# Re-ordering of the SBUF allocations: small tensors grouped, pads added

A Trainium2 kernel in raw Bass, reviewed for correctness before it was run.

## The reference

~~~python
import numpy as np
import jax
import jax.numpy as jnp
def _softmax(x, axis=-1):
    return jax.nn.softmax(x, axis=axis)
def _gelu(x):
    return jax.nn.gelu(x, approximate=True)
def _silu(x):
    return jax.nn.silu(x)
def _sigmoid(x):
    return jax.nn.sigmoid(x)
def _layernorm(x, axis=-1, eps=1e-05):
    m = jnp.mean(x, axis=axis, keepdims=True)
    v = jnp.var(x, axis=axis, keepdims=True)
    return (x - m) / jnp.sqrt(v + eps)
def _scatter_add(tgt, idx, src, axis=0):
    return tgt.at[idx].add(src)
def _segment_sum(src, seg, n):
    return jax.ops.segment_sum(src, seg, n)
kernel_name = 'mk_seq_postln_d1_jaxref_r4_426656'
def setup_inputs(seed: int=0):
    np.random.seed(seed)
    _w = jnp.asarray
    def _L0_attn_setup():
        import jax, jax.numpy as jnp
        import numpy as np
        from jax import lax
        H = 16
        MB = 16
        LR = 1.0
        ROPE_BASE = 10000.0
        LN_EPS = 1e-05
        def _rotate_half(u):
            u1, u2 = jnp.split(u, 2, axis=-1)
            return jnp.concatenate([-u2, u1], axis=-1)
        key = jax.random.key(seed)
        ks = jax.random.split(key, 4)
        B, S, D = (4, 1024, 512)
        x = jax.random.normal(ks[0], (B, S, D), dtype=jnp.float32)
        scale = 1.0 / np.sqrt(D)
        Wk = jax.random.normal(ks[1], (D, D), dtype=jnp.float32) * scale
        Wv = jax.random.normal(ks[2], (D, D), dtype=jnp.float32) * scale
        Wo = jax.random.normal(ks[3], (D, D), dtype=jnp.float32) * scale
        ln_gamma = jnp.ones((D,), dtype=jnp.float32)
        ln_beta = jnp.zeros((D,), dtype=jnp.float32)
        return {'x': x, 'Wk': Wk, 'Wv': Wv, 'Wo': Wo, 'ln_gamma': ln_gamma, 'ln_beta': ln_beta}
    _L0_attn_in = _L0_attn_setup()
    def _L0_ffn_setup():
        import jax, jax.numpy as jnp
        import numpy as np
        H = 512
        E = 8
        TOPK = 2
        I_MOE = 256
        I_SH = 1024
        def _silu_and_mul(gu):
            g, u = jnp.split(gu, 2, axis=-1)
            return jax.nn.silu(g) * u
        key = jax.random.key(seed)
        ks = jax.random.split(key, 6)
        s = lambda *sh: 1.0 / np.sqrt(sh[-2])
        hidden_states = jax.random.normal(ks[0], (2, 256, H), dtype=jnp.float32)
        w_gate = jax.random.normal(ks[1], (H, E), dtype=jnp.float32) * (1.0 / np.sqrt(H))
        w_gate_up = jax.random.normal(ks[2], (E, H, 2 * I_MOE), dtype=jnp.float32) * (1.0 / np.sqrt(H))
        w_down = jax.random.normal(ks[3], (E, I_MOE, H), dtype=jnp.float32) * (1.0 / np.sqrt(I_MOE))
        w_sh_gate_up = jax.random.normal(ks[4], (H, 2 * I_SH), dtype=jnp.float32) * (1.0 / np.sqrt(H))
        w_sh_down = jax.random.normal(ks[5], (I_SH, H), dtype=jnp.float32) * (1.0 / np.sqrt(I_SH))
        return {'hidden_states': hidden_states, 'w_gate': w_gate, 'w_gate_up': w_gate_up, 'w_down': w_down, 'w_sh_gate_up': w_sh_gate_up, 'w_sh_down': w_sh_down}
    _L0_ffn_in = _L0_ffn_setup()
    _d = {'L0_attn_x': _L0_attn_in['x'], 'L0_attn_Wk': _L0_attn_in['Wk'], 'L0_attn_Wv': _L0_attn_in['Wv'], 'L0_attn_Wo': _L0_attn_in['Wo'], 'L0_attn_ln_gamma': _L0_attn_in['ln_gamma'], 'L0_attn_ln_beta': _L0_attn_in['ln_beta'], 'L0_ffn_w_gate': _L0_ffn_in['w_gate'], 'L0_ffn_w_gate_up': _L0_ffn_in['w_gate_up'], 'L0_ffn_w_down': _L0_ffn_in['w_down'], 'L0_ffn_w_sh_gate_up': _L0_ffn_in['w_sh_gate_up'], 'L0_ffn_w_sh_down': _L0_ffn_in['w_sh_down']}
    _x0 = _d['L0_attn_x']
    _d['L0_attn_x'] = jax.random.normal(jax.random.fold_in(jax.random.key(seed), 1), (4, 512, 512), dtype=_x0.dtype)
    del _x0
    return _d
def reference(L0_attn_x, L0_attn_Wk, L0_attn_Wv, L0_attn_Wo, L0_attn_ln_gamma, L0_attn_ln_beta, L0_ffn_w_gate, L0_ffn_w_gate_up, L0_ffn_w_down, L0_ffn_w_sh_gate_up, L0_ffn_w_sh_down):
    def _L0_attn_ref(x, Wk, Wv, Wo, ln_gamma, ln_beta):
        import jax, jax.numpy as jnp
        import numpy as np
        from jax import lax
        H = 16
        MB = 16
        LR = 1.0
        ROPE_BASE = 10000.0
        LN_EPS = 1e-05
        def _rotate_half(u):
            u1, u2 = jnp.split(u, 2, axis=-1)
            return jnp.concatenate([-u2, u1], axis=-1)
        B, S, Dm = x.shape
        Dh = Dm // H
        k = (x @ Wk.T).reshape(B, S, H, Dh).transpose(0, 2, 1, 3)
        v = (x @ Wv.T).reshape(B, S, H, Dh).transpose(0, 2, 1, 3)
        inv_freq = 1.0 / ROPE_BASE ** (jnp.arange(0, Dh, 2, dtype=jnp.float32) / Dh)
        t = jnp.arange(S, dtype=jnp.float32)
        freqs = t[:, None] * inv_freq[None, :]
        emb = jnp.concatenate([freqs, freqs], axis=-1)
        cos, sin = (jnp.cos(emb), jnp.sin(emb))
        k = k * cos + _rotate_half(k) * sin
        nmb = S // MB
        k_c = k.reshape(B, H, nmb, MB, Dh).transpose(2, 0, 1, 3, 4)
        v_c = v.reshape(B, H, nmb, MB, Dh).transpose(2, 0, 1, 3, 4)
        W0 = jnp.broadcast_to(jnp.eye(Dh, dtype=x.dtype), (B, H, Dh, Dh))
        inv_n = 2.0 / (MB * Dh)
        def step(W, kv):
            kc, vc = kv
            z = jnp.einsum('bhsd,bhde->bhse', kc, W)
            grad = jnp.einsum('bhsd,bhse->bhde', kc, (z - vc) * inv_n)
            return (W - LR * grad, z)
        _, zs = lax.scan(step, W0, (k_c, v_c))
        out = zs.transpose(1, 2, 0, 3, 4).reshape(B, H, S, Dh)
        out = out.transpose(0, 2, 1, 3).reshape(B, S, Dm)
        mu = jnp.mean(out, axis=-1, keepdims=True)
        var = jnp.var(out, axis=-1, keepdims=True)
        out = (out - mu) * lax.rsqrt(var + LN_EPS) * ln_gamma + ln_beta
        return out @ Wo.T
    def _L0_ffn_ref(hidden_states, w_gate, w_gate_up, w_down, w_sh_gate_up, w_sh_down):
        import jax, jax.numpy as jnp
        import numpy as np
        H = 512
        E = 8
        TOPK = 2
        I_MOE = 256
        I_SH = 1024
        def _silu_and_mul(gu):
            g, u = jnp.split(gu, 2, axis=-1)
            return jax.nn.silu(g) * u
        orig_shape = hidden_states.shape
        x = hidden_states.reshape(-1, orig_shape[-1])
        router_logits = x @ w_gate
        probs = jax.nn.softmax(router_logits, axis=-1)
        topk_w, topk_ids = jax.lax.top_k(probs, TOPK)
        topk_w = topk_w / jnp.sum(topk_w, axis=-1, keepdims=True)
        combine = jnp.sum(topk_w[..., None] * jax.nn.one_hot(topk_ids, E, dtype=x.dtype), axis=1)
        gu = jnp.einsum('th,ehf->etf', x, w_gate_up)
        act = _silu_and_mul(gu)
        eo = jnp.einsum('eti,eih->eth', act, w_down)
        routed = jnp.einsum('te,eth->th', combine, eo)
        shared = _silu_and_mul(x @ w_sh_gate_up) @ w_sh_down
        return (routed + shared).reshape(orig_shape)
    x = L0_attn_x
    x = _layernorm(x + _L0_attn_ref(x, L0_attn_Wk, L0_attn_Wv, L0_attn_Wo, L0_attn_ln_gamma, L0_attn_ln_beta), axis=-1)
    x = _layernorm(x + _L0_ffn_ref(x, L0_ffn_w_gate, L0_ffn_w_gate_up, L0_ffn_w_down, L0_ffn_w_sh_gate_up, L0_ffn_w_sh_down), axis=-1)
    return x
_drawn_inputs = setup_inputs
def setup_inputs(seed=0):
    import zlib
    import numpy as np
    out = dict(_drawn_inputs(seed))
    spreads = {'L0_attn_ln_gamma': (1.0, 0.2), 'L0_attn_ln_beta': (0.0, 0.1)}
    factors = {}
    for name, (base, spread) in spreads.items():
        noise = np.random.default_rng([zlib.crc32(name.encode()), seed]).standard_normal(out[name].shape)
        drawn = base * np.exp(spread * noise) if base else spread * noise
        out[name] = jnp.asarray(drawn.astype(out[name].dtype))
    for name, factor in factors.items():
        out[name] = (out[name] * factor).astype(out[name].dtype)
    return out
~~~

## The kernel before

This version passed the check below.

Parts that the change does not touch are left out, as marked.

~~~python
from contextlib import ExitStack
import numpy as np
import concourse.bass as bass
from concourse import mybir
F32 = mybir.dt.float32
F32R = mybir.dt.float32r
ALU = mybir.AluOpType
ACT = mybir.ActivationFunctionType
AX = mybir.AxisListType.X
NT = 16
NB = 4
EPS = 1e-5
RT = 23
FULL = 16
SLOTS = FULL * 256 + (RT - FULL) * 128
COLS = SLOTS // 128
ORDER = [0, 1, 16, 2, 3, 17, 4, 5, 18, 6, 7, 19, 8, 9, 20, 10, 11, 21, 12, 13, 22, 14, 15]
HALVES = (2, 1, 2, 0, 2, 1, 1, 0, 2, 1, 1, 0, 2, 1, 0, 0)
WARM = 14
SCAN, DRAIN = (2.6, 1.3, 1.9, 0.6), 2.3
CHAIN, DOWN, TURN = 1.3, 1.3, 0.4
class Queue:
    def __init__(self, sem):
        self.sem, self.count, self.items, self.seen = sem, 0, [], {}
    def wait(self, *tokens):
        for t in tokens:
            if t is None:
                continue
            sem, value = t
            if self.seen.get(id(sem), 0) < value:
                self.seen[id(sem)] = value
                self.items.append(("w", sem, value))
    def op(self, fn, *tokens, inc=True):
        self.wait(*tokens)
        self.items.append(("i", fn, self.sem if inc else None, 1))
        if inc:
            self.count += 1
            return (self.sem, self.count)
        return None
    def dma(self, out, in_, stream, *tokens):
        self.wait(*tokens)
        stream.count += 16
        self.items.append(("i", lambda e: e.dma_start(out, in_), stream.sem, 16))
        return (stream.sem, stream.count)
    def play(self, eng):
        for it in self.items:
            if it[0] == "w":
                eng.wait_ge(it[1], it[2])
            else:
                ins = it[1](eng)
                if it[2] is not None:
                    ins.then_inc(it[2], it[3])
class Stream:
    def __init__(self, sem):
        self.sem, self.count = sem, 0
def program(nc, xT, xtok, wkT, wvT, woT, gam, bet, wg, wgu, wd, wsgu, wsd, cosd, sind, maskd, negid, identd, lowd, constd, upd, out):
    ctx = ExitStack()
    with ctx:
        def sem(name):
            return ctx.enter_context(nc.semaphore(name))
        def sb(stack, name, shape, dt=F32):
            return stack.enter_context(nc.sbuf_tensor(name, [128] + shape, dt))
        PE, DV, AC, PO, SP = (Queue(sem(n)) for n in ("s_pe", "s_dve", "s_act", "s_pool", "s_sp"))
        bank = [ctx.enter_context(nc.psum_tensor(f"bank{i}", [128, 512], F32)) for i in range(8)]
        x1 = sb(ctx, "x1", [NT, 512])
        ident = sb(ctx, "ident", [128])
        RAW = sb(ctx, "RAW", [2, 4096])
        GH = sb(ctx, "GH", [2, 4, 512], F32R)
        GL = sb(ctx, "GL", [2, 4, 512], F32R)
        xh = sb(ctx, "xh", [4, 512], F32R)
        xl = sb(ctx, "xl", [4, 512], F32R)
        logits = sb(ctx, "logits", [NT, 8])
        comb = sb(ctx, "comb", [NT, 8])
        low = sb(ctx, "low", [8, 8])
        mhalf = sb(ctx, "mhalf", [1])
        st = sb(ctx, "st", [4, 6])
        mv = sb(ctx, "mv", [4, 2])
        rstd = sb(ctx, "rstd", [4, 2])
        d_const = Stream(sem("d_const"))
        x1d = nc.dram_tensor("x1d", (2048, 512), F32, kind="Internal").ap()
        yd = nc.dram_tensor("yd", (SLOTS, 512), F32, kind="Internal").ap()
        d_x1d = [Stream(sem(f"d_x1d{k}")) for k in range(NB)]
        items = [("sh", n) for n in range(4)] + [("ex", j) for j in ORDER] + [("sh", n) for n in range(4)]
        eid = ctx.enter_context(nc.sbuf_tensor("eid", [128, RT], mybir.dt.int32))
        d_raw = [Stream(sem("d_raw0")), Stream(sem("d_raw1"))]
        gloaded, dloaded, gdone_, ddone_, gused, dused = {}, {}, {}, {}, {}, {}
        d_rawd = [Stream(sem("d_rawd0")), Stream(sem("d_rawd1"))]
        eid_tok = [None]
        graw = RAW[:, :, 0:2048].rearrange("p a (k n) -> p a k n", k=4)
        draw = RAW[:, :, 2048:3072].rearrange("p a (k n) -> p a k n", k=2)
        DH = xh[:].rearrange("p (a k) n -> p a k n", a=2)
        DL = xl[:].rearrange("p (a k) n -> p a k n", a=2)
        def chunked(ap):
            return ap.rearrange("(k p) n -> p k n", p=128)
        def rawp(w):
            return w % 2 if w > 1 else 0
        def load_g(w, dst, s):
            n = items[w][1]
            SP.dma(dst[:, :, 0:256], chunked(wsgu[:, n * 256:n * 256 + 256]), s)
            gloaded[w] = SP.dma(dst[:, :, 256:512], chunked(wsgu[:, 1024 + n * 256:1280 + n * 256]), s)
        def load_d(w):
            n, p = items[w][1], rawp(w)
            dloaded[w] = SP.dma(draw[:, p, :, :], chunked(wsd[n * 256:n * 256 + 256, :]), d_rawd[p])
        which = {}
        def load_gate(w):
            kind, n = items[w]
            p = rawp(w)
            SP.wait(*(scan_done[3] if w == 3 else gdone_[{2: 1}.get(w, w - 2)]))
            if kind == "sh":
                load_g(w, graw[:, p, :, :], d_raw[p])
            else:
                SP.wait(eid_tok[0])
                s = d_raw[p]
                s.count += 16
                def gate(e):
                    which[w] = e.value_load(eid[0:1, n:n + 1], min_val=0, max_val=7)
                    return e.dma_start(graw[:, p, :, :], wgu[bass.ds(which[w], 1), :, :].rearrange("a (k p) n -> p (a k) n", p=128))
                SP.items.append(("i", gate, s.sem, 16))
                gloaded[w] = (s.sem, s.count)
        def load_down(w):
            kind, n = items[w]
            p = rawp(w)
            SP.wait(*(scan_done[3] if w == 3 else ddone_[{2: 1}.get(w, w - 2)]))
            if kind == "sh":
                load_d(w)
            else:
                sd = d_rawd[p]
                sd.count += 16
                SP.items.append(("i", lambda e: e.dma_start(draw[:, p, :, :], wd[bass.ds(which[w], 1), :, :].rearrange("a (k p) n -> p (a k) n", p=128)),
                                 sd.sem, 16))
                dloaded[w] = (sd.sem, sd.count)
        def load(w):
            load_gate(w)
            load_down(w)
        def split_g(w, ks=(0, 2)):
            p = w % 2
            f = (gused[w - 2],) if w >= 2 else (a_last[w],)
            out = gdone_.get(w, ())
            for k in ks:
                out += split(GH[:, p, k:k + 2, :], GL[:, p, k:k + 2, :], graw[:, rawp(w), k:k + 2, :], gloaded[w], free=f, rest=PO if w < 2 else DV)
            gdone_[w] = out
        def halves_of(w, k):
            return gdone_[w][0:2] if k < 2 else gdone_[w][2:4]
        def split_d(w):
            p = w % 2
            f = (dused[w - 2],) if w >= 2 else (a_last[1],)
            a = AC.op(lambda e: e.activation(DH[:, p, :, :], draw[:, rawp(w), :, :], ACT.Copy), dloaded[w], *f)
            b = PO.op(lambda e: e.tensor_tensor(DL[:, p, :, :], draw[:, rawp(w), :, :], DH[:, p, :, :].bitcast(F32), ALU.subtract), a, dloaded[w], *f)
            ddone_[w] = (a, b)
        a_last = {}
        def high_g0(k):
            return AC.op(lambda e: e.activation(GH[:, 0, k:k + 2, :], xr[:, k:k + 2, :], ACT.Copy), gloaded[0], a_last[0])
        def low_g0(k, a):
            b = DV.op(lambda e: e.tensor_tensor(GL[:, 0, k:k + 2, :], xr[:, k:k + 2, :], GH[:, 0, k:k + 2, :].bitcast(F32), ALU.subtract),
                      a, gloaded[0], a_last[0])
            gdone_[0] = gdone_.get(0, ()) + (a, b)
        def split(hi, lo, src, *tokens, free=(), rest=DV):
            a = AC.op(lambda e: e.activation(hi, src, ACT.Copy), *tokens, *free)
            b = rest.op(lambda e: e.tensor_tensor(lo, src, hi.bitcast(F32), ALU.subtract), a, *tokens, *free)
            return a, b
        pa = ExitStack()
        size = {"late": 0, "first": 0}
        def part(stack, key, name, shape, dt=F32):
            size[key] += int(np.prod(shape))
            return sb(stack, name, shape, dt)
        WH, WL = GH, GL
        KK = RAW[:].rearrange("p a (b n) -> p a b n", b=2)
        vst1 = part(pa, "late", "vst1", [8, 256])
        r = part(pa, "late", "r", [2, 2, 512])
        OH = part(pa, "late", "OH", [4, 512], F32R)
        OL = part(pa, "late", "OL", [4, 512], F32R)
        mask = part(pa, "late", "mask", [64])
        za = part(pa, "late", "za", [2, 256])
        zst = part(pa, "late", "zst", [4, 2, 2, 32])
        zT = part(pa, "late", "zT", [512])
        W = [part(pa, "late", "WA", [256]), part(pa, "late", "WB", [256])]
        colsum = part(pa, "late", "colsum", [512])
        onesr = part(pa, "late", "onesr", [128], F32R)
        oh = part(pa, "late", "oh", [4, 128], F32R)
        ol = part(pa, "late", "ol", [4, 128], F32R)
        bias = part(pa, "late", "bias", [512])
        x1f = part(pa, "late", "x1f", [4, 128])
        wgs = part(pa, "late", "wgs", [4, 8])
        vst0 = sb(pa, "vst0", [8, 256])
        vst = (vst0, vst1)
        xr = sb(pa, "xr", [4, 512])
        kS = sb(pa, "kS", [512])
        shuf = sb(pa, "shuf", [512])
        t1 = sb(pa, "t1", [512])
        cosT = sb(pa, "cosT", [512])
        sinT = sb(pa, "sinT", [512])
        negi = sb(pa, "negi", [256])
        gams = sb(pa, "gams", [4])
        bets = sb(pa, "bets", [4])
        pa.close()
        XH1 = part(ctx, "first", "XH1", [4, 512], F32R)
        XL1 = part(ctx, "first", "XL1", [4, 512], F32R)
        xg = part(ctx, "first", "xg", [2, 2, 512])
        RH = part(ctx, "first", "RH", [2, 4, 256], F32R)
        RL = part(ctx, "first", "RL", [2, 4, 256], F32R)
        cst = part(ctx, "first", "cst", [16 + 2 * RT + NT + 128])
        onec = part(ctx, "first", "onec", [2, NT, COLS + 1], F32R)
        slo = part(ctx, "first", "slo", [2, NT])
        shi = part(ctx, "first", "shi", [2, NT])
        ups = part(ctx, "first", "ups", [256])
        pr, ex, sel, c0, c1, tot, pre = (part(ctx, "first", n, [NT, 8]) for n in ("pr", "ex", "sel", "c0", "c1", "tot", "pre"))
        cmp_ = part(ctx, "first", "cmp", [NT, 64])
        red = part(ctx, "first", "red", [3, NT])
        ce = sb(ctx, "ce", [4, 2, 8])
        many = sb(ctx, "many", [2])
        tile2 = sb(ctx, "tile2", [2, RT])
        base2 = sb(ctx, "base2", [3, 8])
        WW = sb(ctx, "WW", [2, NT])
        SI = ctx.enter_context(nc.sbuf_tensor("SI", [128, 2, NT], mybir.dt.uint32))
        SB = ctx.enter_context(nc.sbuf_tensor("SB", [128, 2, 2, NT], mybir.dt.uint32))
        idxu = ctx.enter_context(nc.sbuf_tensor("idxu", [128, COLS + 1], mybir.dt.uint32))
        if size["late"] > size["first"]:
            sb(ctx, "pad", [size["late"] - size["first"]])
        ah = sb(ctx, "ah", [2, 2, 512], F32R)
        al = sb(ctx, "al", [2, 2, 512], F32R)
        XH0 = sb(ctx, "XH0", [4, 512], F32R)
        XL0 = sb(ctx, "XL0", [4, 512], F32R)
        XH, XL = (XH0, XH1), (XL0, XL1)
        sg = sb(ctx, "sg", [2, 512])
        d_x, d_wo, d_c2 = (Stream(sem(n)) for n in ("d_x", "d_wo", "d_c2"))
        d_xk = [Stream(sem(f"d_xk{k}")) for k in range(4)]
        d_wkk = [Stream(sem(f"d_wk{k}")) for k in range(4)]
        d_wvk = [Stream(sem(f"d_wv{k}")) for k in range(4)]
        d_g0 = Stream(sem("d_g0"))
        d_xt = [Stream(sem("d_xt0")), Stream(sem("d_xt1"))]
        stage = KK[:, 1, :, :]
        t_ones0 = DV.op(lambda e: e.memset(colsum[:], 1.0))
        for n in range(WARM):
            PE.op(lambda e: e.matmul(bank[7][:, 0:128], colsum[:, 0:128], colsum[:, 0:128], start=True, stop=True), t_ones0, inc=False)
        t_x, t_wk, t_wv = [], [], []
        d_wk0 = Stream(sem("d_wk0b"))
        for k in range(4):
            t_x.append(SP.dma(xr[:, k, :], xT[128 * k:128 * k + 128, 0:512], d_xk[k]))
            if k == 0:
                t_wk.append(SP.dma(stage[:, 0, 0:256], wkT[0:128, 0:256], d_wkk[0]))
                t_wk0 = SP.dma(stage[:, 0, 256:512], wkT[0:128, 256:512], d_wk0)
            else:
                t_wk.append(SP.dma(stage[:, 0, 512 * k:512 * k + 512], wkT[128 * k:128 * k + 128, :], d_wkk[k]))
        for k in range(4):
            t_wv.append(SP.dma(stage[:, 1, 512 * k:512 * k + 512], wvT[128 * k:128 * k + 128, :], d_wvk[k]))
        d_rope = Stream(sem("d_rope"))
        SP.dma(cosT[:], cosd, d_rope)
        t_rope = SP.dma(sinT[:], sind, d_rope)
        t_ident = SP.dma(ident[:], identd, d_const)
        for dst, src in ((mask, maskd), (negi, negid), (gams, gam), (bets, bet),
                         (low[:].rearrange("p a b -> p (a b)"), lowd), (wgs, chunked(wg))):
            t_c2 = SP.dma(dst[:] if dst in (mask, negi, gams, bets, wgs) else dst, src, d_c2)
        wor = x1[:, 12:16, :]
        t_wo = SP.dma(wor, chunked(woT), d_wo)
        t_mh = PO.op(lambda e: e.memset(mhalf[:], -0.5))
        xs, ws = {}, {}
        for k in range(4):
            xs[0, k] = split(xh[:, k, :], xl[:, k, :], xr[:, k, :], t_x[k])
            if k == 0:
                ws[0, 0] = split(WH[:, 0, 0, 0:256], WL[:, 0, 0, 0:256], stage[:, 0, 0:256], t_wk[0])
                ws0b = split(WH[:, 0, 0, 256:512], WL[:, 0, 0, 256:512], stage[:, 0, 256:512], t_wk0)
            else:
                ws[0, k] = split(WH[:, 0, k, :], WL[:, 0, k, :], stage[:, 0, 512 * k:512 * k + 512], t_wk[k])
        for k in range(4):
            ws[1, k] = split(WH[:, 1, k, :], WL[:, 1, k, :], stage[:, 1, 512 * k:512 * k + 512], t_wv[k], rest=PO)
        t_stage_free = ws[1, 3][1]
        t_ones = AC.op(lambda e: e.activation(onesr[:], colsum[:, 0:128], ACT.Copy), t_ones0)
        t_bias, t_wos = [None], []
        wob, sums = (KK[:, 1, m, :].rearrange("p (k n) -> p k n", k=4) for m in range(2))
        t_sum = {}
        def wo_scale():
            t_wob.extend([AC.op(lambda e, k=k: e.activation(wob[:, k, :], wor[:, k, :], ACT.Copy, scale=bets[:, k:k + 1]), t_wo, t_c2, t_stage_free)
                          for k in range(4)])
            for k in (0, 1):
                wo_gamma(k)
        def wo_gamma(k):
            t_wosc[k] = AC.op(lambda e: e.activation(wor[:, k, :], wor[:, k, :], ACT.Copy, scale=gams[:, k:k + 1]), t_wob[k], t_c2)
        t_wob = []
        t_wosc = {}
        def wo_sum(key, src, tok, at):
            a = PO.op(lambda e: e.tensor_tensor(sums[:, at, :], src[:, 0, :], src[:, 1, :], ALU.add), tok[0], tok[1])
            b = PO.op(lambda e: e.tensor_tensor(sums[:, at + 1, :], src[:, 2, :], src[:, 3, :], ALU.add), tok[2], tok[3])
            t_sum[key] = PO.op(lambda e: e.tensor_tensor(sums[:, at, :], sums[:, at, :], sums[:, at + 1, :], ALU.add), a, b)
        def wo_bias():
            t = PE.op(lambda e: e.matmul(bank[7][:], onesr[:].bitcast(F32), sums[:, 0, :], start=True, stop=True),
                      t_ones, t_sum["bias"], *free[7])
            t_bias[0] = AC.op(lambda e: e.activation(bias[:], bank[7][:], ACT.Copy), t)
            free[7] = (t_bias[0],)
        def wo_means():
            t = PE.op(lambda e: e.matmul(bank[7][:], onesr[:].bitcast(F32), sums[:, 2, :], start=True, stop=True),
                      t_ones, t_sum["mean"], *free[7])
            t_cs[0] = AC.op(lambda e: e.activation(colsum[:], bank[7][:], ACT.Copy, scale=1.0 / 512), t)
            free[7] = (t_cs[0],)
        def wo_centre(k):
            t_wosc[k] = DV.op(lambda e: e.tensor_tensor(wor[:, k, :], wor[:, k, :], colsum[:], ALU.subtract), t_cs[0], t_wosc[k])
        def wo_high(k):
            t_woh[k] = AC.op(lambda e: e.activation(OH[:, k, :], wor[:, k, :], ACT.Copy), t_wosc[k])
        def wo_low(k):
            b = DV.op(lambda e: e.tensor_tensor(OL[:, k, :], wor[:, k, :], OH[:, k, :].bitcast(F32), ALU.subtract), t_woh[k])
            t_wos.extend((t_woh[k], b))
        t_woh = {}
        free = {i: () for i in range(8)}
        scan_done = {}
        def products(q, u, b, ks=range(4)):
            j, hg = u % 2, u // 2
            for k in ks:
                for n, (wt, xx) in enumerate(((WH, xh), (WH, xl), (WL, xh))):
                    t = PE.op(lambda e, k=k, wt=wt, xx=xx, n=n: e.matmul(
                        bank[b][:], wt[:, j, k, hg * 128:hg * 128 + 128], xx[:, k, :], start=(k == 0 and n == 0), stop=(k == 3 and n == 2)),
                        *free[b], (ws0b if (j, k) == (0, 0) and hg > 1 else ws[j, k])[n == 2], xs[q, k][n == 1], inc=(k == 3 and n == 2))
            return t
        def arrange(q, u, b, t):
            j, hg, par = u % 2, u // 2, q % 2
            kT = KK[:, par, 0, hg * 512:hg * 512 + 512]
            kst = KK[:, par, 1, hg * 512:hg * 512 + 512]
            def gone():
                return (t_bias[0], t_cs[0]) if q == 1 else scan_done.get(q - 2, ())
            if j == 0:
                kb, shb, tb_, f = rope_bufs[hg % 2 if q == 0 else 0]
                a = AC.op(lambda e: e.activation(kb, bank[b][:], ACT.Copy), t, *f)
                free[b] = (a,)
                def v4(ap):
                    return ap.rearrange("p (n b s) -> p n b s", n=8, b=4)
                def tab(ap):
                    v = ap[:, q * 128:q * 128 + 128].rearrange("p (n s) -> p n s", n=8)
                    return v.unsqueeze(2).to_broadcast([128, 8, 4, 16])
                p = PO.op(lambda e: e.tensor_tensor(v4(tb_), v4(kb), tab(cosT), ALU.mult), a, t_rope, *f)
                def rest():
                    s = DV.op(lambda e: e.stream_shuffle(shb, kb, [(i + 16) % 32 for i in range(32)]), a, *f)
                    s2 = (DV if q == 0 and hg < 2 else PO).op(lambda e: e.tensor_tensor(v4(shb), v4(shb), tab(sinT), ALU.mult), s, t_rope)
                    return lambda: rest2(s2)
                def rest2(s2):
                    s3 = DV.op(lambda e: e.tensor_tensor(kT, shb, tb_, ALU.add), s2, p, t_stage_free, *gone())
                    f[:] = [s3]
                    ready[q].append(s3)
                    return (lambda: rest3(s3)) if q == 0 else rest3(s3)
                def rest3(s3):
                    kready[q].append(DV.op(lambda e: e.transpose(kst, kT), s3, *gone()))
            else:
                vv = vst[par][:, :, 64 * hg:64 * hg + 64]
                def rest():
                    s = DV.op(lambda e: e.transpose(vv, bank[b][:].rearrange("p (n x) -> p n x", n=8)), t, *gone())
                    free[b] = (s,)
                    vready[q].append(s)
            return rest
        rope_bufs = [(kS[:], shuf[:], t1[:], []),
                     (zT[:], za[:].rearrange("p a b -> p (a b)"), x1f[:].rearrange("p a b -> p (a b)"), [])]
        last_proj = [None]
        ready, kready, vready = ({q: [] for q in range(NB + 1)} for _ in range(3))
        t_cs = [None]
        tu = {}
        def first(j, ks):
            for k in ks:
                for u in range(j, 8, 2):
                    tu[u] = products(0, u, 4 * j + u // 2, [k])
        first(0, range(4))
        first(1, range(3))
        a0, a2 = (arrange(0, u, u // 2, tu[u]) for u in (0, 2))
        a0 = a0()
        a2 = a2()
        a0 = a0()
        a4 = arrange(0, 4, 2, tu[4])
        a2 = a2()
        a6 = arrange(0, 6, 3, tu[6])
        a0()
        a4 = a4()
        a6 = a6()
        a2()
        a4 = a4()
        a6 = a6()
        wo_scale()
        wtok = [None, None]
        rtok = [None, None]
        ztok = [None, None]
        for h in (0, 1):
            t = PE.op(lambda e, h=h: e.matmul(bank[2 + h][:, 0:256], ident[:], negi[:], start=True, stop=False, skip_group_check=True),
                      t_ident, t_c2, *free[2 + h])
            wtok[h] = AC.op(lambda e, h=h: e.activation(W[h][:], bank[2 + h][:, 0:256], ACT.Copy, scale=-1.0 / 256), t)
        for k in (2, 3):
            wo_gamma(k)
        first(1, [3])
        a4()
        a6()
        for u in (1, 3, 5, 7):
# ... lines 385 to 398 left out
        def scan_r(n, h):
# ... lines 400 to 405 left out
            for b in range(2):
                rtok[h] = AC.op(lambda e, b=b: e.activation(r4[:, :, b, :], r4[:, :, b, :], ACT.Copy, scale=mask[:, 32 * b:32 * b + 1]), s, t_c2)
            rdone[n, h] = rtok[h]
        rdone = {}
# ... lines 410 to 426 left out
        def norm_stats(src, tok, slot):
            a = DV.op(lambda e: e.bn_stats(st[:, slot, :], src), tok, mvfree.get(slot))
            b = DV.op(lambda e: e.bn_aggr(mv[:, slot, :], st[:, slot, :]), a)
            c = PO.op(lambda e: e.tensor_scalar(rstd[:, slot, 0:1], mv[:, slot, 1:2], EPS, None, ALU.add), b)
            return PO.op(lambda e: e.tensor_tensor(rstd[:, slot, 1:2], rstd[:, slot, 0:1], mhalf[:], ALU.pow), c, t_mh)
        def out_rows(i):
            par = (i // 4) % 2
# ... lines 434 to 449 left out
        def t_one(i):
            b = 6
            for g in range(4):
                t = PE.op(lambda e, g=g: e.transpose(bank[b][:, g * 128:g * 128 + 128], zT[:, g * 128:g * 128 + 128], ident[:]),
                          state["zT"], *free[b], inc=(g == 3))
            state["T1"] = t
# ... lines 456 to 476 left out
        def stats_two(i):
            a = DV.op(lambda e: e.scalar_tensor_tensor(out=x1[:, i, :], in0=bank[7][:], scalar=rstd[:, 0, 1:2], in1=x1[:, i, :],
                                                       op0=ALU.mult, op1=ALU.add), state["WO"], state["n1"], state["xb", i])
            free[7] = (a,)
            n2 = norm_stats(x1[:, i, :], a, 1)
            state["n2"] = PO.op(lambda e: e.tensor_scalar(mv[:, 1, 1:2], mv[:, 1, 0:1], rstd[:, 1, 1:2], -1.0, ALU.mult, ALU.mult), n2)
        def norm_two(i):
            state["x1"] = AC.op(lambda e: e.activation(x1[:, i, :], x1[:, i, :], ACT.Identity, bias=mv[:, 1, 1:2], scale=rstd[:, 1, 1:2]),
                                state["n2"])
            mvfree[1] = state["x1"]
# ... lines 487 to 489 left out
        def t_three(i):
            b = 7
            for g in range(4):
                t = PE.op(lambda e, g=g: e.transpose(bank[b][:, g * 128:g * 128 + 128], x1[:, i, g * 128:g * 128 + 128], ident[:]),
                          x1done[i], *free[b], inc=(g == 3))
            a = AC.op(lambda e: e.activation(x1f[:].rearrange("p a b -> p (a b)"), bank[b][:], ACT.Copy), t, state.get("R"))
            free[b] = (a,)
            state["x1f"] = a
        def router(i):
# ... lines 499 to 502 left out
            state["R"] = t
            state["lg"] = AC.op(lambda e: e.activation(logits[:, i, :], bank[b][:, 0:8], ACT.Copy), t)
            free[b] = (state["lg"],)
        early = []
        xfree = [None, None]
        xtok_ = {}
        def turn_x(i, base=4):
            b, h, c = base + i % 2, (i // 4) % 2, (i % 4) * 128
            for g in range(4):
                t = PE.op(lambda e, g=g: e.transpose(bank[b][:, g * 128:g * 128 + 128], x1[:, i, g * 128:g * 128 + 128], ident[:]),
                          x1done[i], *free[b], inc=(g == 3))
            free[b] = split(XH[h][:, :, c:c + 128], XL[h][:, :, c:c + 128], bank[b][:].rearrange("p (a b) -> p a b", a=4), t, free=(xfree[h], *(ready[3] if i < 4 else ()), *(scan_done[3] if h and i < 8 else ())))
# ... lines 515 to 583 left out
        STAGES = [(3, False, fetch_x), (3, False, out_rows), (4, False, zt), (5, True, t_one), (5, False, hi_z), (6, False, residual),
# ... lines 585 to 591 left out
        def slot(n):
# ... lines 593 to 612 left out
            if n == 41:
                AC.op(lambda e: e.activation(rstd[:, 3, 0:1], mhalf[:], ACT.Silu), t_mh)
            if q + 1 < NB:
                for _ in range(HALVES[loc]):
# ... lines 617 to 691 left out
        LAST = 4 * NT - 4 + STAGES[-1][0]
        FILL = {n: SCAN[n % 4] for n in range(48, 64)}
# ... lines 694 to 726 left out
        def routing():
            a = DV.op(lambda e: e.tensor_reduce(red[:, 0, :], logits[:], AX, ALU.max))
            a = DV.op(lambda e: e.tensor_tensor(pr[:], logits[:], bc(red[:, 0, :]), ALU.subtract), a)
            a = AC.op(lambda e: e.activation(ex[:], pr[:], ACT.Exp), a)
            yield 0
# ... lines 732 to 738 left out
            yield 0
            lw = low[:].rearrange("p a b -> p (a b)").unsqueeze(1).to_broadcast([128, NT, 64])
            b = DV.op(lambda e: e.tensor_tensor(cmp_[:], cmp_[:], lw, ALU.mult), b)
            yield 0
# ... lines 743 to 753 left out
            c = DV.op(lambda e: e.reciprocal(red[:, 1, :], red[:, 0, :]), c)
            c = DV.op(lambda e: e.tensor_tensor(comb[:], pr[:], bc(red[:, 1, :]), ALU.mult), c)
            yield 1
            tp = PE.op(lambda e: e.matmul(bank[6][:, 0:128], ups[:, 0:128], sel[:].rearrange("p t e -> p (t e)"), start=True, stop=True), s, t_c3, *free[6])
# ... lines 758 to 784 left out
            yield 0
            v2 = v[:, 128:128 + 16 * RT].rearrange("p (k a b) -> p k a b", k=2, b=8)
            y = DV.op(lambda e: e.tensor_scalar(ce[:, 3, 1, :], ce[:, up, 1, :], many[:, 1:2], None, ALU.add), x, c)
            for k, (ends_, of) in enumerate(((ce[:, up, 0, :], c), (ce[:, 3, 1, :], y))):
                z = DV.op(lambda e, k=k, ends_=ends_: e.tensor_tensor(v2[:, k, :, :], ends_.unsqueeze(1).to_broadcast([128, RT, 8]),
                                                                  cst[:, 16 + k * RT:16 + (k + 1) * RT].unsqueeze(2).to_broadcast([128, RT, 8]), ALU.is_le), of)
            z = DV.op(lambda e: e.tensor_reduce(tile2[:].rearrange("p k a -> p (k a)"), v[:, 128:128 + 16 * RT].rearrange("p (c b) -> p c b", b=8), AX, ALU.add), z)
            g = DV.op(lambda e: e.tensor_scalar(v[:, 0:RT], tile2[:, 0, :], 8.0, None, ALU.is_ge), z)
            z = DV.op(lambda e: e.tensor_scalar(tile2[:, 1, :], tile2[:, 1, :], -8.0, None, ALU.add), z)
            z = DV.op(lambda e: e.tensor_tensor(tile2[:, 1, :], tile2[:, 1, :], v[:, 0:RT], ALU.mult), z, g)
            z = DV.op(lambda e: e.tensor_tensor(tile2[:, 0, :], tile2[:, 0, :], tile2[:, 1, :], ALU.add), z)
            z = DV.op(lambda e: e.tensor_scalar(eid[:], tile2[:, 0, :], 7.0, None, ALU.min), z)
            eid_tok[0] = z
            yield 0
# ... lines 799 to 819 left out
            for j, mm, tm in ((0, ex, m0), (1, sel, m1)):
                a = DV.op(lambda e, mm=mm: e.tensor_tensor(pr[:], incl[:], mm[:], ALU.mult), x, tm, b)
                a = DV.op(lambda e, j=j: e.tensor_reduce(red[:, j, :], pr[:], AX, ALU.add), a)
                a = DV.op(lambda e, j=j: e.tensor_copy(SI[:, j, :], red[:, j, :]), a)
                b = DV.op(lambda e, mm=mm: e.tensor_tensor(pr[:], comb[:], mm[:], ALU.mult), a)
                b = DV.op(lambda e, j=j: e.tensor_reduce(WW[:, j, :], pr[:], AX, ALU.add), b)
            wtoks["SI"], wtoks["WW"] = a, b
# ... lines 827 to 830 left out
            c = DV.op(lambda e: e.tensor_copy(shi[:], SB[:, 1, :, :]), c)
            iota = cst[:, 16 + 2 * RT + NT:16 + 2 * RT + NT + 128]
            oc = onec[:].rearrange("p j t c -> p (j t) c")
            ids = cst[:, 16 + 2 * RT:16 + 2 * RT + NT].unsqueeze(2).to_broadcast([128, NT, COLS + 1])
            c = DV.op(lambda e: e.tensor_tensor(oc, iota[:, 0:COLS + 1].unsqueeze(1).to_broadcast([128, 2 * NT, COLS + 1]),
                                                shi[:].rearrange("p j t -> p (j t)").unsqueeze(2).to_broadcast([128, 2 * NT, COLS + 1]), ALU.is_equal), c, t_c3)
# ... lines 837 to 893 left out
        def turn_r(j):
            p = j % 2
            toks = []
            for h in range(strips(j)[1]):
                b = 4 + h
                for g in range(4):
                    t = PE.op(lambda e, g=g, h=h, b=b: e.transpose(bank[b][:, g * 128:g * 128 + 128], xg[:, p, h, g * 128:g * 128 + 128], ident[:]),
                              gtok[j], *free[b], inc=(g == 3))
                free[b] = split(RH[:, p, :, h * 128:h * 128 + 128], RL[:, p, :, h * 128:h * 128 + 128],
                                bank[b][:].rearrange("p (a b) -> p a b", a=4), t, free=(rfree[p],))
                toks += list(free[b])
            xgfree[p] = t
            if j + 2 < RT:
                gather(j + 2)
            rdone_[j] = toks
# ... lines 909 to 946 left out
        def turn_s(j, m):
            w, p = 4 + j, j % 2
            for g in range(2):
                t = PE.op(lambda e, g=g: e.transpose(bank[2][:, g * 128:g * 128 + 128], sg[:, 0, g * 128:g * 128 + 128], ident[:]),
                          m, *free[2], inc=(g == 1))
            sgfree[0] = t
# ... lines 953 to 983 left out
        split_d(4)
        for j in range(RT + 1):
            if j < RT:
                load_down(j + 6)
                if j + 1 < RT:
                    turn_r(j + 1)
                turn = None
# ... lines 991 to 999 left out
            if turn is not None:
                turn_s(j, turn)
                turn = None
            if j < RT:
                split_d(j + 5)
        t_y = tuple((s.sem, s.count) for s in d_yy)
# ... lines 1006 to 1025 left out
        def finish(i):
            s = i % 4
            t = norm_stats(x1[:, i, :], acc_tok[i], s)
            m = PO.op(lambda e: e.tensor_scalar(mv[:, s, 1:2], mv[:, s, 0:1], rstd[:, s, 1:2], -1.0, ALU.mult, ALU.mult), t)
            def scale():
                f = AC.op(lambda e: e.activation(x1[:, i, :], x1[:, i, :], ACT.Identity, bias=mv[:, s, 1:2], scale=rstd[:, s, 1:2]), m)
                mvfree[s] = f
                last_out[0] = SP.dma(out[i * 128:i * 128 + 128, :], x1[:, i, :], d_out, f)
# ... lines 1034 to 1040 left out
        fetch(1)
        base = 4 + RT
        seq = [(base + n, q) for n, q in ((0, 2), (0, 3), (1, 2), (1, 3), (2, 2), (3, 2), (2, 3), (3, 3))]
        jobs = {1: (join, 0), 2: (join, 4), 3: (finish, 0), 4: (join, 8), 5: (join, 12), 6: (finish, 4), 7: (finish, 8)}
# ... lines 1045 to 1065 left out
        SP.wait(last_out[0])
        block = ctx.enter_context(nc.Block())
        @block.sync
        def _(eng):
# ... lines 1070 to 1082 left out
def constants():
# ... lines 1084 to 1089 left out
    rows = np.arange(128)
    mask = ((rows[:, None] % 32) // 16 == np.arange(64)[None, :] // 32).astype(np.float32)
    negi = np.float32(-256.0) * (rows[:, None] % 32 == np.arange(256)[None, :] % 32).astype(np.float32)
    low = np.tile((np.arange(8)[None, :] < np.arange(8)[:, None]).astype(np.float32).reshape(1, 64), (128, 1))
    return {"cos": np.tile(cos, (4, 1)), "sin": np.tile(sin, (4, 1)), "mask": mask, "negi": negi,
            "ident": np.eye(128, dtype=np.float32), "low": low,
            "const": np.concatenate([np.tile(256.0 * np.arange(8) + 128.0, (128, 1)), np.tile(256.0 * np.arange(8), (128, 1)),
                                     np.tile([n if n < FULL else FULL + (n - FULL) // 2 for n in range(RT)], (128, 1)), np.tile(np.arange(RT), (128, 1)),
                                     np.arange(NT)[None, :] * 128 + rows[:, None], np.tile(np.arange(128), (128, 1))], 1).astype(np.float32),
            "up": np.concatenate([(rows[:, None] < rows[None, :]), np.ones((128, 128))], 1).astype(np.float32)}
def kernel(**inputs):
# ... lines 1101 to 1105 left out
    arrays = [
# ... lines 1107 to 1112 left out
        ("wsgu", inputs["L0_ffn_w_sh_gate_up"]), ("wsd", inputs["L0_ffn_w_sh_down"]),
        ("cos", c["cos"]), ("sin", c["sin"]), ("mask", c["mask"]), ("negi", c["negi"]),
        ("ident", c["ident"]), ("low", c["low"]), ("const", c["const"]), ("up", c["up"]),
    ]
    nc = bacc.Bacc("TRN2", target_bir_lowering=False, num_devices=1)
    given, args = {}, []
    for name, a in arrays:
        a = np.ascontiguousarray(a)
        given[f"in_{name}"] = a
        args.append(nc.dram_tensor(f"in_{name}", a.shape, mybir.dt.from_np(a.dtype), kind="ExternalInput").ap())
    args.append(nc.dram_tensor("out_x", (2048, 512), F32, kind="ExternalOutput").ap())
# ... lines 1124 to 1127 left out
~~~

## The change

The change rearranges the SBUF map without touching any instruction. Small persistent tensors are gathered ahead of `x1`, and small phase-A tensors are placed behind the large ones. `mv`, `rstd` and `eid` join the other small tensors after `idxu`. The pads `padl` and `padf` make the large buffers `vst0`, `xr`, `ah`, `al`, `XH0` and `XL0` start at regular offsets, while the large buffers that share bytes across the two phases keep doing so in the same pairs.

~~~diff
--- before.py
+++ after.py
@@ -61,28 +61,25 @@
         def sb(stack, name, shape, dt=F32):
             return stack.enter_context(nc.sbuf_tensor(name, [128] + shape, dt))
         PE, DV, AC, PO, SP = (Queue(sem(n)) for n in ("s_pe", "s_dve", "s_act", "s_pool", "s_sp"))
         bank = [ctx.enter_context(nc.psum_tensor(f"bank{i}", [128, 512], F32)) for i in range(8)]
+        ident = sb(ctx, "ident", [128])
+        logits = sb(ctx, "logits", [NT, 8])
+        comb = sb(ctx, "comb", [NT, 8])
+        low = sb(ctx, "low", [8, 8])
+        st = sb(ctx, "st", [4, 6])
+        mhalf = sb(ctx, "mhalf", [1])
         x1 = sb(ctx, "x1", [NT, 512])
-        ident = sb(ctx, "ident", [128])
         RAW = sb(ctx, "RAW", [2, 4096])
         GH = sb(ctx, "GH", [2, 4, 512], F32R)
         GL = sb(ctx, "GL", [2, 4, 512], F32R)
         xh = sb(ctx, "xh", [4, 512], F32R)
         xl = sb(ctx, "xl", [4, 512], F32R)
-        logits = sb(ctx, "logits", [NT, 8])
-        comb = sb(ctx, "comb", [NT, 8])
-        low = sb(ctx, "low", [8, 8])
-        mhalf = sb(ctx, "mhalf", [1])
-        st = sb(ctx, "st", [4, 6])
-        mv = sb(ctx, "mv", [4, 2])
-        rstd = sb(ctx, "rstd", [4, 2])
         d_const = Stream(sem("d_const"))
         x1d = nc.dram_tensor("x1d", (2048, 512), F32, kind="Internal").ap()
         yd = nc.dram_tensor("yd", (SLOTS, 512), F32, kind="Internal").ap()
         d_x1d = [Stream(sem(f"d_x1d{k}")) for k in range(NB)]
         items = [("sh", n) for n in range(4)] + [("ex", j) for j in ORDER] + [("sh", n) for n in range(4)]
-        eid = ctx.enter_context(nc.sbuf_tensor("eid", [128, RT], mybir.dt.int32))
         d_raw = [Stream(sem("d_raw0")), Stream(sem("d_raw1"))]
         gloaded, dloaded, gdone_, ddone_, gused, dused = {}, {}, {}, {}, {}, {}
         d_rawd = [Stream(sem("d_rawd0")), Stream(sem("d_rawd1"))]
         eid_tok = [None]
@@ -168,20 +165,21 @@
         vst1 = part(pa, "late", "vst1", [8, 256])
         r = part(pa, "late", "r", [2, 2, 512])
         OH = part(pa, "late", "OH", [4, 512], F32R)
         OL = part(pa, "late", "OL", [4, 512], F32R)
-        mask = part(pa, "late", "mask", [64])
         za = part(pa, "late", "za", [2, 256])
         zst = part(pa, "late", "zst", [4, 2, 2, 32])
         zT = part(pa, "late", "zT", [512])
-        W = [part(pa, "late", "WA", [256]), part(pa, "late", "WB", [256])]
         colsum = part(pa, "late", "colsum", [512])
-        onesr = part(pa, "late", "onesr", [128], F32R)
         oh = part(pa, "late", "oh", [4, 128], F32R)
         ol = part(pa, "late", "ol", [4, 128], F32R)
         bias = part(pa, "late", "bias", [512])
         x1f = part(pa, "late", "x1f", [4, 128])
+        W = [part(pa, "late", "WA", [256]), part(pa, "late", "WB", [256])]
+        onesr = part(pa, "late", "onesr", [128], F32R)
+        mask = part(pa, "late", "mask", [64])
         wgs = part(pa, "late", "wgs", [4, 8])
+        part(pa, "late", "padl", [288])
         vst0 = sb(pa, "vst0", [8, 256])
         vst = (vst0, vst1)
         xr = sb(pa, "xr", [4, 512])
         kS = sb(pa, "kS", [512])
@@ -213,10 +211,14 @@
         WW = sb(ctx, "WW", [2, NT])
         SI = ctx.enter_context(nc.sbuf_tensor("SI", [128, 2, NT], mybir.dt.uint32))
         SB = ctx.enter_context(nc.sbuf_tensor("SB", [128, 2, 2, NT], mybir.dt.uint32))
         idxu = ctx.enter_context(nc.sbuf_tensor("idxu", [128, COLS + 1], mybir.dt.uint32))
+        mv = sb(ctx, "mv", [4, 2])
+        rstd = sb(ctx, "rstd", [4, 2])
+        eid = ctx.enter_context(nc.sbuf_tensor("eid", [128, RT], mybir.dt.int32))
         if size["late"] > size["first"]:
             sb(ctx, "pad", [size["late"] - size["first"]])
+        sb(ctx, "padf", [224])
         ah = sb(ctx, "ah", [2, 2, 512], F32R)
         al = sb(ctx, "al", [2, 2, 512], F32R)
         XH0 = sb(ctx, "XH0", [4, 512], F32R)
         XL0 = sb(ctx, "XL0", [4, 512], F32R)
~~~

## The check

The check is the build for the chip, then a run in the instruction-level simulator with its race detector on. The run must end, and the outputs must be finite and agree with the reference within bounds. The ways it can end:

A. it passes
B. a data race: two accesses to the same memory (SBUF, PSUM or DRAM) that nothing orders, a PSUM bank conflict among them
C. a semaphore race: a wait that different increments can meet, or an increment or clear that is not ordered with a wait and can change what the wait sees
D. deadlock or hang: instructions wait on each other for ever, whether the build finds the cycle, the simulator stops, or the run times out
E. NaN or inf turns up in an output or on the way
F. wrong values: finite, but they differ from the reference by more than the check allows
G. a read of memory that was never written or still holds another tile's data, or an access out of bounds
H. the build refuses the kernel: no space, an operand or instruction that the hardware rules do not allow, or a check of the builder such as low-precision accumulation
I. the chip stops the program with an error

## The review, before the run

No instruction or token changes, so semaphore counts and waits stay as in the passing version. The risk is which tensors now share bytes. The tensors of `pa` are freed by `pa.close()`, and what `sb(ctx, ...)` allocates after that line is laid over them until their space is used up. Offsets below are in fp32 words per partition from the start of that shared region.

**Phase-A side.** The "late" tensors sum to 13024, and `padl` brings them to 13312. Then come `vst0` 13312–15360, `xr` to 17408, `kS` to 17920, `shuf` to 18432, `t1` to 18944, `cosT` to 19456, `sinT` to 19968, `negi` to 20224, then `gams` and `bets`.

**Second side.** With COLS = 39, "first" sums to 14014. It exceeds "late", so `pad` is not allocated. `ce` through `idxu` add 304, giving 14318 packed or 14328 if each tensor is rounded to 8 words. `mv`, `rstd` and `eid` follow. With rounding, `padf` ends at exactly 14592, which suggests rounding was assumed.

**The place that deserves the least trust: `mv` and `rstd`.** They now lie at about 14328–14344, inside `vst0`. Relative to `vst0`, `mv` is words 1016–1023 (row 3, columns 248–255) and `rstd` is words 1024–1031 (row 4, columns 0–7). Without rounding both fall in row 3. Before the change they sat ahead of the overlay and shared bytes with nothing.

They are not second-phase tensors. `norm_stats` writes `mv` on DVE and `rstd` on Pool, and `stats_two` and `norm_two` use them for every tile during the scan. `vst0` is live at the same time. It holds V for q = 0 and q = 2, written by `e.transpose(vv, bank[b]...)`. A quarter has 16 slots for 8 microbatches, so rows 3 and 4 should be consumed near slots 6–9 and 38–41. Tile statistics recur every four slots.

Ordering: the `vst0` transpose waits on `t` and `*gone()`, which is the PE product and `scan_done[0]` for q = 2. Neither names the Pool ops of `norm_stats` or ACT's `norm_two`. In the other direction, Pool's `rstd` write waits only on `bn_aggr`, and `norm_two` waits only on `state["n2"]`. A DVE transpose queued after `bn_aggr` can hit `mv` or `rstd` while Pool or ACT reads or writes them. Some pairs may be ordered by chance through other waits, but nothing orders all of them. The ACT write to `rstd[:, 3, 0:1]` at `n == 41` waits only on `t_mh` and also lands in `vst0`.

Even where order exists, the values are wrong. V elements become means and rstd values. A variance may be overwritten by a negative V before `ALU.pow` with -0.5, which would give NaN.

**Checked and found safe.**
- `eid` also overlays `vst0`, but it is written only in `routing()`, after V is finished.
- `ah` 14592–16640 still covers `vst0` and `xr`; `al` to 18688 still covers `xr`, `kS`, `shuf` and `t1`.
- `XH0` 18688–20736 still covers `t1`, `cosT`, `sinT`, `negi`, `gams` and `bets`, so its guard `ready[3]` still fits. `XL0` lies beyond `pa`.
- `XH1`, `XL1`, `xg` and `RH` still cover `vst1`, `r`, `OH` and `OL`.
- `cst` now covers `oh` instead of `WB` and `colsum`. Its load is not shown; `ups` already overlaid tail tensors (`ol`, `bias`), so a late wait is likely.
- `pr` moves from `bias` to `x1f`, whose last reader is the final router matmul, before the logits that routing needs.
- Space: 480 + 28672 + 14592 + 9216 = 52960 words, or 211840 bytes. The Trainium skill's SBUF page gives about 208 KiB usable (212992 bytes), so it fits.
- Shapes, dtypes, PSUM banks and DMA streams are untouched.

The race detector should report before the outputs are compared.

A 2%, B 76%, C 1%, D 1%, E 6%, F 12%, G 1%, H 1%, I 0%.

Forecast: B.

## The result

The version read memory that it had not written, or went out of bounds.

~~~text
RuntimeError: Attempt to read data for sbuf tensor vst0 (id: 36) accessed memory that's potentially conflicting with
  - mv (line 62, 
~~~

## The repair

A later version passed the same check. Against the failing version:

~~~diff
--- before.py
+++ after.py
@@ -58,22 +58,25 @@
     with ctx:
         def sem(name):
             return ctx.enter_context(nc.semaphore(name))
         def sb(stack, name, shape, dt=F32):
             return stack.enter_context(nc.sbuf_tensor(name, [128] + shape, dt))
         PE, DV, AC, PO, SP = (Queue(sem(n)) for n in ("s_pe", "s_dve", "s_act", "s_pool", "s_sp"))
         bank = [ctx.enter_context(nc.psum_tensor(f"bank{i}", [128, 512], F32)) for i in range(8)]
         ident = sb(ctx, "ident", [128])
         logits = sb(ctx, "logits", [NT, 8])
-        comb = sb(ctx, "comb", [NT, 8])
         low = sb(ctx, "low", [8, 8])
         st = sb(ctx, "st", [4, 6])
         mhalf = sb(ctx, "mhalf", [1])
+        mv = sb(ctx, "mv", [4, 2])
+        rstd = sb(ctx, "rstd", [4, 2])
+        eid = ctx.enter_context(nc.sbuf_tensor("eid", [128, RT], mybir.dt.int32))
+        sb(ctx, "padh", [88])
         x1 = sb(ctx, "x1", [NT, 512])
         RAW = sb(ctx, "RAW", [2, 4096])
         GH = sb(ctx, "GH", [2, 4, 512], F32R)
         GL = sb(ctx, "GL", [2, 4, 512], F32R)
         xh = sb(ctx, "xh", [4, 512], F32R)
         xl = sb(ctx, "xl", [4, 512], F32R)
         d_const = Stream(sem("d_const"))
         x1d = nc.dram_tensor("x1d", (2048, 512), F32, kind="Internal").ap()
         yd = nc.dram_tensor("yd", (SLOTS, 512), F32, kind="Internal").ap()
@@ -198,32 +201,30 @@
         RL = part(ctx, "first", "RL", [2, 4, 256], F32R)
         cst = part(ctx, "first", "cst", [16 + 2 * RT + NT + 128])
         onec = part(ctx, "first", "onec", [2, NT, COLS + 1], F32R)
         slo = part(ctx, "first", "slo", [2, NT])
         shi = part(ctx, "first", "shi", [2, NT])
         ups = part(ctx, "first", "ups", [256])
         pr, ex, sel, c0, c1, tot, pre = (part(ctx, "first", n, [NT, 8]) for n in ("pr", "ex", "sel", "c0", "c1", "tot", "pre"))
         cmp_ = part(ctx, "first", "cmp", [NT, 64])
         red = part(ctx, "first", "red", [3, NT])
+        comb = part(ctx, "first", "comb", [NT, 8])
         ce = sb(ctx, "ce", [4, 2, 8])
         many = sb(ctx, "many", [2])
         tile2 = sb(ctx, "tile2", [2, RT])
         base2 = sb(ctx, "base2", [3, 8])
         WW = sb(ctx, "WW", [2, NT])
         SI = ctx.enter_context(nc.sbuf_tensor("SI", [128, 2, NT], mybir.dt.uint32))
         SB = ctx.enter_context(nc.sbuf_tensor("SB", [128, 2, 2, NT], mybir.dt.uint32))
         idxu = ctx.enter_context(nc.sbuf_tensor("idxu", [128, COLS + 1], mybir.dt.uint32))
-        mv = sb(ctx, "mv", [4, 2])
-        rstd = sb(ctx, "rstd", [4, 2])
-        eid = ctx.enter_context(nc.sbuf_tensor("eid", [128, RT], mybir.dt.int32))
         if size["late"] > size["first"]:
             sb(ctx, "pad", [size["late"] - size["first"]])
-        sb(ctx, "padf", [224])
+        sb(ctx, "padf", [136])
         ah = sb(ctx, "ah", [2, 2, 512], F32R)
         al = sb(ctx, "al", [2, 2, 512], F32R)
         XH0 = sb(ctx, "XH0", [4, 512], F32R)
         XL0 = sb(ctx, "XL0", [4, 512], F32R)
         XH, XL = (XH0, XH1), (XL0, XL1)
         sg = sb(ctx, "sg", [2, 512])
         d_x, d_wo, d_c2 = (Stream(sem(n)) for n in ("d_x", "d_wo", "d_c2"))
         d_xk = [Stream(sem(f"d_xk{k}")) for k in range(4)]
         d_wkk = [Stream(sem(f"d_wk{k}")) for k in range(4)]
~~~

## Which parts matter

Each of these was run through the same check:

- only the part of the repair at lines 71 to 71 (from `x1 = sb(ctx, "x1", [NT, 512])`) of the failing version: was refused by the build ("ValueError: Tensor name 'mv' already used (TensorDebugInfo(tensor_name='mv', format='NHC', shape=VecI64([128, 4, 2]))) /   line 1130, in kernel: program(nc, *args) /   line 219, in program: mv = sb(ctx, "mv", [4, 2])")
- only the part of the repair at lines 207 to 207 (from `ce = sb(ctx, "ce", [4, 2, 8])`) of the failing version: was refused by the build ("ValueError: Tensor name 'comb' already used (TensorDebugInfo(tensor_name='comb', format='NHC', shape=VecI64([128, 16, 8]))) /   line 1127, in kernel: program(nc, *args) /   line 207, in program: comb = part(ctx, "first", "comb", [NT, 8])")
- the repair without its part at lines 67 to 67 (from `comb = sb(ctx, "comb", [NT, 8])`) of the failing version: was refused by the build ("ValueError: Tensor name 'comb' already used (TensorDebugInfo(tensor_name='comb', format='NHC', shape=VecI64([128, 16, 8]))) /   line 1128, in kernel: program(nc, *args) /   line 211, in program: comb = part(ctx, "first", "comb", [NT, 8])")
- the repair without its part at lines 215 to 220 (from `mv = sb(ctx, "mv", [4, 2])`) of the failing version: was refused by the build ("ValueError: Tensor name 'mv' already used (TensorDebugInfo(tensor_name='mv', format='NHC', shape=VecI64([128, 4, 2]))) /   line 1130, in kernel: program(nc, *args) /   line 219, in program: mv = sb(ctx, "mv", [4, 2])")

## Why

**The fault.** `mv` and `rstd` are live throughout the scan, but the change allocates them after `pa.close()`. What is allocated there is laid over the phase-A tensors until their space is used up, and phase A is still running when `norm_stats` first uses these two. They land inside `vst0`, which holds V for the even quarters.

**The arithmetic**, in fp32 words from the start of the shared region:

- The "late" tensors sum to 13024 and `part(pa, "late", "padl", [288])` brings them to 13312. So `vst0`, declared `[8, 256]`, covers 13312 to 15360.
- On the other side "first" sums to 14014, with COLS = 4992 / 128 = 39. `ce` to `idxu` add 304, which gives 14318 packed, or 14328 if each tensor is rounded to 8 words.
- `mv = sb(ctx, "mv", [4, 2])` and `rstd = sb(ctx, "rstd", [4, 2])` therefore lie at 14328 to 14344, which is words 1016 to 1032 of `vst0`. Packed, they start at word 1006. Either way they are inside.

**How the message comes about.** V is written through `vst0` by `e.transpose(vv, bank[b]...)`. Later `e.bn_aggr(mv[:, slot, :], st[:, slot, :])` or another write to `mv` takes some of the same bytes. V is then read through `vst0`, by this reading in a scan step, and the simulator refuses: "Attempt to read data for sbuf tensor vst0 (id: 36) accessed memory that's potentially conflicting with" `mv`. Line 62 is the `return stack.enter_context(...)` inside `sb`, where such tensors are made.

The overlays that passed before are one-way: the phase-A tensor is finished, then its successor is written. Here writes to `mv` fall between a write of V and its later reads, so in this instruction order some read meets the other tensor's data whatever waits are added.

**The repair.** What cures it, by this reading, is that `mv` and `rstd` move up among the tensors before `x1`. There they share bytes with nothing, as in the version before the change. This removes the overlap itself, so it is a cure and does not merely quiet the check. The deletion after `idxu` is the other half of the same move.

The rest keeps the layout, by this reading:

- `comb` leaves the head (128 words) and `mv`, `rstd` and `eid` enter it (8 + 8 + 24 when rounded). `padh` of 88 makes up the difference, so `x1` stays at word 480.
- `comb` joins "first", and `padf` falls from 224 to 136 (224 + 40 − 128). `ah` still starts at 14592.
- `eid` is written in `routing()`. `tile2`, also written there, already lay over `vst0` in the version that passed. Moving `eid` was probably not needed.

**The runs of parts** decide nothing here. All four were refused because a name was declared twice ("Tensor name 'mv' already used", "Tensor name 'comb' already used"). They show only that each move has two halves.

A smaller repair would be to move `mv` and `rstd` alone ahead of `x1` and raise `padf` by 16. Not run.

**Not settled.** The message is cut off after `mv`, so other tensors may have been listed. The reading instruction is not named, and the scan lines that read V are left out. The race detector did not stop the run first; whether it would have objected later is not shown.

## On a chip

Yes, by the code: `mv` and `vst0` name the same SBUF bytes while both are in use, so the scan would take means and variances for V, or the layer norm would take V for statistics, and nothing in the kernel shown would report it. The Trainium skill's "Trainium Architecture — The Big Picture" adds that unsynchronised concurrent access to the same memory is a real hazard. No chip run is shown.

## The review in hindsight

The review named the cause but chose another letter. It placed `mv` at words 1016 to 1023 of `vst0`, saw that both are live during the scan, and called this the place that deserves the least trust. The message names the same two tensors.

The step that went wrong is "The race detector should report before the outputs are compared." It took missing order between engines to be what the simulator would meet first. Two paragraphs earlier it had written "Even where order exists, the values are wrong. V elements become means and rstd values." That sentence needed one more question: through which tensor were those bytes last written when the scan reads V? V is written into `vst0`, statistics are written into `mv` over it, and V is read again through `vst0`. That is a read of bytes holding another tensor's data, whether or not a token orders the pair. The review put this case under wrong values or NaN and gave G 1%.

The offsets, the space count and the clearance of the large buffers agree with the repair, which keeps `x1` and `ah` at the same words. The repair also moves `eid` out of the overlay, so the clearance of `eid` was not tested.

## What to carry to other kernels

When allocations are reordered around the point where a scope closes, list for each moved tensor its first write and last use, and lay them beside those of the tensor whose bytes it now shares. A hand-over can be safe when the first tensor's last use is ordered before the second's first write; a write to one tensor that falls between a write and a later read of the other on the same bytes is not, whatever the semaphores say. Work out the offsets with numbers, since a small tensor moved for tidiness can fall inside a large live one. When such an overlap is found, expect the simulator to refuse the read as another tensor's data, perhaps before any race is reported.
